# A change to a kernel

A Trainium2 kernel in raw Bass. Each change is traced through the code before it is run; then its result is given, and at the end why.

## The inputs

From the reference program:

~~~python
kernel_name = 'mk_macaron_d1_jaxref_r8_0da64a'
_drawn_inputs = setup_inputs
def setup_inputs(seed: int=0):
    np.random.seed(seed)
    _w = jnp.asarray
    def _L0_attn_setup():
        import jax, jax.numpy as jnp
        import numpy as np
        BATCH, SEQ, D_EMBED, N_HEADS, D_HEAD = (1, 256, 128, 16, 64)
        MASK_VAL = 10000000000.0
        key = jax.random.key(seed)
        ks = jax.random.split(key, 5)
        s = 1.0 / np.sqrt(D_EMBED).astype(np.float32)
        return {'x': jax.random.normal(ks[0], (BATCH, SEQ, D_EMBED), jnp.float32), 'W_Q': jax.random.normal(ks[1], (N_HEADS, D_HEAD, D_EMBED), jnp.float32) * s, 'W_K': jax.random.normal(ks[2], (N_HEADS, D_HEAD, D_EMBED), jnp.float32) * s, 'W_V': jax.random.normal(ks[3], (N_HEADS, D_HEAD, D_EMBED), jnp.float32) * s, 'W_O': jax.random.normal(ks[4], (N_HEADS, D_EMBED, D_HEAD), jnp.float32) * s}
    _L0_attn_in = _L0_attn_setup()
    def _L0_ffn_setup():
        import jax, jax.numpy as jnp
        import numpy as np
        NEG_INF = jnp.float32(-1000000000.0)
        def _router(x, Wr, br, top_k=2):
            logits = jnp.einsum('bsd,de->bse', x, Wr) + br
            _, top_idx = jax.lax.top_k(logits, top_k)
            num_experts = logits.shape[-1]
            mask = jnp.any(top_idx[..., None] == jnp.arange(num_experts), axis=-2)
            sparse_logits = jnp.where(mask, logits, NEG_INF)
            weights = jax.nn.softmax(sparse_logits, axis=-1)
            return (weights, top_idx, mask)
        key = jax.random.key(seed)
        ks = jax.random.split(key, 8)
        B, S, D, E, H = (4, 256, 128, 8, 512)
        sd = 1.0 / np.sqrt(D)
        sh = 1.0 / np.sqrt(H)
        x = jax.random.normal(ks[0], (B, S, D), dtype=jnp.float32)
        Wr = jax.random.normal(ks[1], (D, E), dtype=jnp.float32) * sd
        br = jnp.zeros((E,), dtype=jnp.float32)
        W1 = jax.random.normal(ks[2], (E, D, H), dtype=jnp.float32) * sd
        b1 = jnp.zeros((E, H), dtype=jnp.float32)
        W2 = jax.random.normal(ks[3], (E, H, D), dtype=jnp.float32) * sh
        b2 = jnp.zeros((E, D), dtype=jnp.float32)
        return {'x': x, 'Wr': Wr, 'br': br, 'W1': W1, 'b1': b1, 'W2': W2, 'b2': b2}
    _L0_ffn_in = _L0_ffn_setup()
    _d = {'L0_attn_x': _L0_attn_in['x'], 'L0_attn_W_Q': _L0_attn_in['W_Q'], 'L0_attn_W_K': _L0_attn_in['W_K'], 'L0_attn_W_V': _L0_attn_in['W_V'], 'L0_attn_W_O': _L0_attn_in['W_O'], 'L0_ffn_Wr': _L0_ffn_in['Wr'], 'L0_ffn_br': _L0_ffn_in['br'], 'L0_ffn_W1': _L0_ffn_in['W1'], 'L0_ffn_b1': _L0_ffn_in['b1'], 'L0_ffn_W2': _L0_ffn_in['W2'], 'L0_ffn_b2': _L0_ffn_in['b2']}
    _x0 = _d['L0_attn_x']
    _d['L0_attn_x'] = jax.random.normal(jax.random.fold_in(jax.random.key(seed), 1), (8, 512, 128), dtype=_x0.dtype)
    del _x0
    return _d
def setup_inputs(seed=0):
    import zlib
    import numpy as np
    out = dict(_drawn_inputs(seed))
    spreads = {'L0_ffn_br': (0.0, 0.1), 'L0_ffn_b1': (0.0, 0.1), 'L0_ffn_b2': (0.0, 0.1)}
    factors = {}
    for name, (base, spread) in spreads.items():
        noise = np.random.default_rng([zlib.crc32(name.encode()), seed]).standard_normal(out[name].shape)
        drawn = base * np.exp(spread * noise) if base else spread * noise
        out[name] = jnp.asarray(drawn.astype(out[name].dtype))
    for name, factor in factors.items():
        out[name] = (out[name] * factor).astype(out[name].dtype)
    return out
~~~

## The kernel

This version passes the check below. Parts that the changes do not touch are left out, as marked.

~~~python
import concourse.bass as bass
from concourse import mybir
from contextlib import ExitStack
def macaron_block_kernel(
    nc: bass.Bass,
    x: bass.AP,
    w_q: bass.AP,
    w_k: bass.AP,
    w_v: bass.AP,
    w_o: bass.AP,
    w_r: bass.AP,
    b_r: bass.AP,
# ... lines 13 to 17 left out
):
# ... lines 19 to 25 left out
    P = 128
    BATCH, SEQ, D = x.shape
# ... lines 28 to 33 left out
    EXPERTS, _, HIDDEN = w_1.shape
# ... lines 35 to 39 left out
    R = 2
    TS = R * P
    ROW = D + 16
    TOK, BEST, GATE1, STEP = range(D, D + 4)
    EARLY = 8
    NTS = [0, (TOP * TOKENS + EXPERTS * (TS - 1)) // TS]
    def full_tiles(batches):
        return -(-(TOP * batches * SEQ - EXPERTS * (TS - 1)) // TS)
    def whole_by(batches):
        return -(-(TOP * batches * SEQ - EARLY * P - EXPERTS * (TS - 1)) // TS)
    SEEN = range(3, 7)
    ORDERED = whole_by(SEEN[-1])
    UNITS_LEFT = (TOP * TOKENS - EARLY * P + EXPERTS * (P - 1)) // P
    LATE_HALVES = EXPERTS + 1 if (UNITS_LEFT - EXPERTS) % 2 else EXPERTS
    LAST_FULL = (UNITS_LEFT - LATE_HALVES) // 2 - ORDERED
    FIRST_NEEDED = EXPERTS - 2
    LAST_KINDS = [0] * FIRST_NEEDED + [1] * FIRST_NEEDED + [1] * (LATE_HALVES - FIRST_NEEDED) + [0] * (LAST_FULL - FIRST_NEEDED)
    HALVES = [1] * EARLY + [0] * ORDERED + LAST_KINDS
    NTS[0] = len(HALVES)
    FIRST = [0, NTS[0]]
    RESULTS = [sum(P if h else TS for h in HALVES[:n]) for n in range(NTS[0] + 1)]
    assert TOP * 2 * SEQ - EXPERTS * (P - 1) > (EARLY - 1) * P and whole_by(SEEN[0]) > 0
    LANDED = {0: 2, EARLY: SEEN[0], **{EARLY + whole_by(b - 1): b for b in SEEN[1:]}, EARLY + ORDERED: BATCH}
    def half(f, n):
        return f == 0 and HALVES[n] == 1
    def halved(c):
        return c < NTS[0] and HALVES[c] == 1
    def side(f, n):
        return (n + (1 - f) * (NTS[0] - 1)) % 2
    def ring_slot(c):
        return c % RING[0] if c < NTS[0] else (c - NTS[0]) % RING[1]
    def last_user(c):
        return max([b for b in range(c) if ring_slot(b) == ring_slot(c)], default=None)
    def landed(c):
        return 16 * sum(ring_slot(b) == ring_slot(c) for b in range(c + 1))
    def splits(c):
        return sum(not half(0, n) for n in range(min(c, NTS[0]))) + max(0, c - NTS[0])
    UNITS = [(0, range(0, 2)), (0, range(2, 5)), (0, range(5, BATCH)), *((1, range(b, b + 1)) for b in range(BATCH))]
    U1 = 3
    TABLES = [[(0, EARLY, range(0, 2)), (EARLY, EARLY + ORDERED, range(2, SEEN[-1])), (EARLY + ORDERED, NTS[0], range(SEEN[-1], BATCH))],
              [(0, full_tiles(6), range(0, 6)), (full_tiles(6), full_tiles(7), range(6, 7)), (full_tiles(7), NTS[1], range(7, BATCH))]]
    TURNS = [(), ()]
    FIRST_DONE = TABLES[0][2][0] + 2 * FIRST_NEEDED
    assert SEQ == 2 * TS and FIRST_DONE < NTS[0]
    def done_after(b):
# ... lines 85 to 97 stand in the diff
            return ctx.enter_context(nc.sbuf_tensor(name, shape, dt))
        def sem(name):
            return ctx.enter_context(nc.semaphore(name))
        ident = sb("ident", [P, P])
        causal = sb("causal", [P, SEQ])
        before_bf = sb("before_bf", [P, P], bf16)
        ones_bf = sb("ones_bf", [P, P], bf16)
        ones = sb("ones", [P, P])
        wq_hi, wk_hi, wv_hi = (sb(f"w{n}_hi", [D, PAIRS * P], fp32r) for n in "qkv")
        wq_lo, wk_lo, wv_lo = (sb(f"w{n}_lo", [D, PAIRS * P], fp32r) for n in "qkv")
        wo_t = sb("wo_t", [P, PAIRS * D])
        w2_sb = sb("w2_sb", [P, EXPERTS * CHUNKS * D])
        b1_t = sb("b1_t", [P, EXPERTS * CHUNKS])
        b2_bc = sb("b2_bc", [P, EXPERTS, D])
        wr_sb = sb("wr_sb", [D, EXPERTS])
        br_bc = sb("br_bc", [P, EXPERTS])
        xg = [sb(f"xg{i}", [P, R * ROW])[:, :] for i in range(RING[1])]
        w1_raw = [sb(f"w1_raw{i}", [D, HIDDEN])[:, :] for i in range(RING[1])]
        xr1 = [sb(f"xr1_{i}", [P, QT, ROW])[:, :, :] for i in range(2)]
        xh = [sb(f"xh{i}", [D, P]) for i in range(2)]
        y_sb = [sb(f"y_sb{i}", [P, R, D]) for i in range(YRING)]
        class Lots:
            def __init__(self, name, columns):
                self.columns, self.used = columns, 0
                self.t = sb(name, [P, columns])
            def __call__(self, columns):
                self.used += columns
                assert self.used <= self.columns
                return self.t[:, self.used - columns:self.used]
        xs = sb("xs", [P, TILES, D])
        lot = Lots("arena", 11776)
        xr0 = lot(TILES * ROW).rearrange("p (t d) -> p t d", t=TILES)
        b2g = [[lot(R * D).rearrange("p (r d) -> p r d", r=R) for i in range(4)]]
        lot.used = 0
        b2g.append([lot(R * D).rearrange("p (r d) -> p r d", r=R) for i in range(4)])
        lot.used = 0
        P_COL = [0, P, 3 * P, 6 * P]
        PT_COL = [0, 4 * P, 7 * P, 9 * P]
        probs = [[lot(10 * P) for h in range(2)] for i in range(2)]
        probs_t = lot(20 * P)
        v_sb = [lot(QT * 4 * P).rearrange("p (k m) -> p k m", k=QT) for i in range(2)]
        lot.used -= 2 * QT * 4 * P
        behind_h_t = lot.used + 2 * CHUNKS * TS
        h_t = [lot(CHUNKS * TS).rearrange("p (k m) -> p k m", k=CHUNKS) for i in range(2)]
        free = [*range(4 * R * D, behind_h_t - 2 * CHUNKS * TS, SEQ), *range(behind_h_t, lot.columns - SEQ + 1, SEQ)]
# ... lines 143 to 265 left out
        psum = ctx.enter_context(nc.psum_tensor("psum", [P, 8, 512], fp32))
        bank = [psum[:, i, :] for i in range(8)]
        x_loaded = [sem(f"x_loaded{u}") for u in range(U1)]
# ... lines 269 to 284 left out
        logits_ps = sem("logits_ps")
        logits_taken = sem("logits_taken")
# ... lines 287 to 295 left out
        there_ready = sem("there_ready")
# ... lines 297 to 299 left out
        order_ps = sem("order_ps")
        hits_ready = sem("hits_ready")
        facts_ps = sem("facts_ps")
        tabled = sem("tabled")
# ... lines 304 to 365 left out
        def starts_table(f, n):
            return n in [n0 for n0, _, _ in TABLES[f]]
        def table_of(f, n):
            return [n0 <= n < n1 for n0, n1, _ in TABLES[f]].index(True)
        def tables(f, t):
            return f * len(TABLES[0]) + t + 1
# ... lines 372 to 380 left out
        def first_unit(g):
            return [g in batches for _, batches in UNITS[:U1]].index(True)
        def rows_of(u):
            f, batches = UNITS[u]
            return xr1[batches[0] % 2] if f else xr0[:, unit_tiles(u), :]
# ... lines 386 to 391 left out
        XT_BANK, AUX = bank[2], bank[3]
# ... lines 393 to 396 left out
        RANKS0, FACTS0 = AUX[:, 0:64], AUX[:, 64:64 + 2 * LAST]
# ... lines 398 to 408 left out
        def route_step(b):
            return 5 if b + 1 < BATCH else 4
        def counted(i):
            b, s = divmod(i, PAIRS)
            if s == 0 and b >= 2:
                return b - 2
            return BATCH - 2 if i == STEPS - 2 else None
        TURN_STEP, PUT_STEP, JOIN_STEP = 4, 4, 5
        KEY_STEP, ORDER_STEP, LIST_STEP = 2, 3, 5
        def prob_tile(i, h, t):
            return probs[i % 2][h][:, P_COL[t]:P_COL[t] + (t + 1) * P]
        block = ctx.enter_context(nc.Block())
        @block.sync
        def _(sp):
            def blank_rows(f, row):
                rows = x_slots[f][bass.ds(row, TS), :].rearrange("(p r) d -> p (r d)", r=R)
                return sp.dma_start(rows, blank[:, :])
            x_tiles = x_rows.rearrange("(t p) d -> p t d", p=P)
            for u in range(U1):
                sp.dma_start(xs[:, unit_tiles(u), :], x_tiles[:, unit_tiles(u), :]).then_inc(x_loaded[u], 16)
            sp.dma_start(wq_nat, w_q.rearrange("(j a) h e -> (a h) j e", a=2)).then_inc(w_loaded, 16)
            sp.dma_start(wk_nat, w_k.rearrange("(j a) h e -> (a h) j e", a=2)).then_inc(w_loaded, 16)
            sp.dma_start(wv_nat, w_v.rearrange("(j a) h e -> (a h) j e", a=2)).then_inc(w_loaded, 16)
            sp.dma_start(wo_nat, w_o.rearrange("a e h -> e a h")).then_inc(w_loaded, 16)
            sp.dma_start(b2_bc[:, :, :], b_2.rearrange("(o e) d -> o e d", o=1).broadcast_to([P, EXPERTS, D])).then_inc(w2_loaded, 16)
            sp.dma_start(w2_sb[:, :].rearrange("p (e d) -> p e d", d=D), w_2.rearrange("e (c p) d -> p (e c) d", p=P)).then_inc(w2_loaded, 16)
            sp.wait_ge(zeros_ready, 1)
            for f in range(2):
                blank_rows(f, SPARE).then_inc(blanked[f], 16)
            def blank_ends(f, first, experts):
                _, values = nc.values_load_multi_w_load_instructions(
                    end_i[f][0:1, first:first + experts], engines=[mybir.EngineType.SP], min_val=0, max_val=SPARE - TS,
                    skip_runtime_bounds_check_because="an expert's rows end a tile before its region's end at the latest")
                for row in values:
                    blank_rows(f, row).then_inc(blanked[f], 16)
            known = {}
            def know(f, n):
                if starts_table(f, n):
                    sp.wait_ge(tabled, tables(f, table_of(f, n)))
                known[f, n] = number_of(mybir.EngineType.SP, row_i[f], n, SPARE), expert(mybir.EngineType.SP, f, n)
            def load_tile(f, n):
                c = FIRST[f] + n
                if (f, n) not in known:
                    know(f, n)
# ... lines 453 to 458 stand in the diff
                    sp.wait_ge(bias_ps, 1)
                elif before is not None and halved(before):
                    sp.wait_ge(up_ps, 2 * (before + 1))
                elif before is not None:
                    sp.wait_ge(w1_lo_ready, splits(before + 1))
                sp.dma_start(w1_raw[ring_slot(c)], w_1[bass.ds(e, 1), :, :].rearrange("o d n -> (o d) n")).then_inc(w1_loaded[ring_slot(c)], 16)
# ... lines 465 to 472 stand in the diff
                            sp.wait_ge(x_put[b], SCATTERED)
                if f == 0 and n in LANDED:
                    puts = TOP * QT * LANDED[n]
                    for j in range(UNDERWAY):
                        sp.wait_ge(x_lane[j], 16 * len(range(j, puts, UNDERWAY)))
                if before is not None:
                    sp.wait_ge(row_taken, before + 1)
                if half(f, n):
                    sp.dma_start(xg[ring_slot(c)][:, 0:ROW], x_slots[f][bass.ds(row, P), :]).then_inc(xg_loaded[ring_slot(c)], 16)
                else:
                    sp.dma_start(xg[ring_slot(c)], x_slots[f][bass.ds(row, TS), :].rearrange("(p r) d -> p (r d)", r=R)).then_inc(xg_loaded[ring_slot(c)], 16)
                if n + 1 < NTS[f] and not starts_table(f, n + 1):
                    know(f, n + 1)
            def store_tile(n):
                sp.wait_ge(y_ready, n + 1)
                r = 1 if half(0, n) else R
                sp.dma_start(y_tiles[RESULTS[n]:RESULTS[n + 1], :].rearrange("(p r) d -> p r d", r=r), y_sb[n % YRING][:, 0:r, :]).then_inc(y_stored[n % YRING], 16)
            def spread_sums(i):
                par = i % 2
                sp.wait_ge(inv_ready, i + 1)
                sp.dma_start(inv_dram[par].rearrange("h q t -> q h t"), inv_sum[par][:, :, :]).then_inc(inv_stored, 16)
                sp.wait_ge(inv_stored, 16 * (i + 1))
                for h in range(2):
                    sp.dma_start(
                        inv_bc[par][h * DH:(h + 1) * DH, :, :],
                        inv_dram[par, h].rearrange("q (o t) -> o q t", o=1).broadcast_to([DH, P, QT]),
                    ).then_inc(inv_loaded[par], 16)
            for n in range(NTS[0]):
                load_tile(0, n)
                if n >= BEHIND:
                    store_tile(n - BEHIND)
            for n in range(NTS[0] - BEHIND, NTS[0]):
                store_tile(n)
            for k in range(TOP):
                sp.dma_start(batch_rows(y_rows, k * BATCH + BATCH - 1),
                             causal[:, 0:P].rearrange("p (o d) -> p o d", o=1).broadcast_to([P, QT, D])).then_inc(rows_zeroed, 16)
            for i in range(STEPS):
                spread_sums(i)
                if STEPS - 4 <= i < STEPS - 4 + RING[1]:
                    load_tile(1, i - (STEPS - 4))
            def fetch_results(b):
                if b == 0 or done_after(b) > done_after(b - 1):
                    for j in range(YRING):
                        sp.wait_ge(y_put[j], R * stored(last_in_place(j, min(done_after(b), DIRECT))))
                for k in range(TOP):
                    sp.dma_start(ye[b][k], batch_rows(y_rows, k * BATCH + b)).then_inc(ye_loaded[b], 16)
# ... lines 519 to 524 left out
            sp.wait_ge(out_stored, 16 * BATCH)
        @block.gpsimd
        def _(pool):
# ... lines 528 to 580 left out
            def put(u, k, t, done):
                f = UNITS[u][0]
                at_tile = unit_tiles(u).start + t
                pool.indirect_dma_start(
                    out=x_slots[f][:, :], out_offset=bass.IndirectOffsetOnAxis(ap=slot[f][:, k, at_tile:at_tile + 1], axis=0),
                    in_=rows_of(u)[:, t, :], in_offset=None).then_inc(done, 16)
# ... lines 587 to 635 left out
            for u in range(U1):
# ... lines 637 to 657 left out
            for i in range(STEPS):
# ... lines 659 to 672 left out
                if b >= 2 and first <= s < first + QT:
                    pool.wait_ge(routed, U1 + b - 1)
                    for k in range(TOP):
                        put(U1 + b - 2, k, s - first, x_put[b - 2])
            pool.wait_ge(routed, U1 + 7)
            for j in range(TOP * QT):
# ... lines 679 to 684 left out
                put(U1 + 6, j % TOP, j // TOP, x_put[6])
            pool.wait_ge(rows_zeroed, 16 * TOP)
            for n in range(DIRECT):
                put_results(n)
                if n == LAST_PUT_AT + 6:
# ... lines 690 to 692 left out
                if n == LAST_PUT_AT:
                    pool.wait_ge(routed, U1 + 8)
                for j in range(TOP * QT):
                    if n == LAST_PUT_AT + max(j // 2, j - 3):
                        put(U1 + 7, j % TOP, j // TOP, x_put[7])
        @block.scalar
        def _(act):
# ... lines 700 to 734 left out
                act.activation(w1_hi[side(f, n)][:, :], w1_raw[ring_slot(c)], ACT.Copy).then_inc(w1_hi_ready, 1)
            def high_x(f, n):
                c = FIRST[f] + n
                act.wait_ge(xgt_ps, c + 1)
                wait(act, up_ps, 2 * (c - 1))
                if half(f, n):
                    act.activation(xh[side(f, n)][:, :], XT_BANK[:, 0:P], ACT.Copy).then_inc(xg_hi_ready, 1)
                else:
                    act.activation(xg_hi[side(f, n)][:, :], XT_BANK[:, 0:TS], ACT.Copy).then_inc(xg_hi_ready, 1)
            known = {}
            def relu(f, n):
                c = FIRST[f] + n
                rows = P if half(f, n) else TS
                if starts_table(f, n):
                    act.wait_ge(tabled, tables(f, table_of(f, n)))
                e = expert(mybir.EngineType.Activation, f, n)
                known[n] = e
                wait(act, y_ps, c - 1)
                for k in range(CHUNKS):
                    if k % 2 == 0:
                        act.wait_ge(up_ps, 2 * c + k // 2 + 1)
                    ins = act.activation(h_t[side(f, n)][:, k, 0:rows], H_BANKS[side(f, n)][k // 2][:, k % 2 * rows:(k % 2 + 1) * rows], ACT.Relu,
                                         bias=b1_t[:, bass.ds(e * CHUNKS + k, 1)])
                    if k % 2 == 1:
                        ins.then_inc(h_ready, 1)
            def weigh_bias(n):
                act.wait_ge(row_taken, FIRST[1] + n + 1)
                act.wait_ge(y_ready, FIRST[1] + n - 3)
                for r in range(R):
                    ins = act.activation(b2g[1][n % 4][:, r, :], b2_bc[:, bass.ds(known[n], 1), :].rearrange("p o d -> p (o d)"), ACT.Copy,
                                         scale=gate[n % 4][:, r:r + 1])
                ins.then_inc(b2_ready, 1)
            width_of_last = len(UNITS[U1 - 1][1]) * QT
            def experts(f):
                for n in range(f, NTS[f]):
                    turning = n + 1 in TURNS[f]
                    if not turning and n + 1 < NTS[f]:
                        high_x(f, n + 1)
                    relu(f, n)
                    if f == 1:
                        weigh_bias(n)
                    if f == 0 and n < width_of_last:
                        normalise_tile(TILES - width_of_last + n)
                    if turning:
                        high_w(f, n + 1)
# ... lines 780 to 788 stand in the diff
            def take_q(i):
                act.wait_ge(qk_ps, 2 * i + 2)
                wait(act, s_ps, S_USES * (i - 1))
                act.activation(q_hi[i % 2][:, :], Q_BANK, ACT.Copy).then_inc(q_hi_ready, 1)
            def take_k(i):
                act.wait_ge(qk_ps, 2 * i + 1)
                act.activation(k_hi[i % 2][:, :], K_BANK, ACT.Copy).then_inc(k_hi_ready, 1)
            def take_v(c, ring):
                act.wait_ge(v_ps, c + 1)
                wait(act, z_ps, V_PAIRS * (c // QT - 1))
                act.activation(v_sb[c // QT % 2][:, c % QT, :], ring, ACT.Copy).then_inc(v_ready, 1)
            def exps(i, use, tiles):
                act.wait_ge(max_ready, S_USES * i + use + 1)
                for t in tiles:
                    for h in range(2):
                        ins = act.activation(prob_tile(i, h, t), prob_tile(i, h, t), ACT.Exp, scale=-1.0,
                                             bias=neg_max[i % 2][:, h, t:t + 1], accum_out=row_sum[i % 2][:, h, t:t + 1])
                ins.then_inc(exp_done, 1)
            def transposed(i):
                wait(act, z_ps, i)
                for g in (0, 2, 3):
                    act.wait_ge(pt_ps, PT_USES * i + g + 1)
                    act.activation(four_turned(g), turned_bank(i, g), ACT.Copy).then_inc(pt_act, 1)
            def attention():
                take_k(0)
                take_q(0)
                for c in range(QT - 1):
                    take_v(c, (RING_A, RING_B)[c % 2])
                for i in range(STEPS):
                    b, s = divmod(i, PAIRS)
                    if i == STEPS - 1:
                        act.wait_ge(s_ps, S_USES * (STEPS - 1))
                        high_w(1, 0)
                    if i > 0:
                        transposed(i - 1)
                    if i == STEPS - 1:
                        high_x(1, 0)
                    exps(i, 0, [3])
                    if i + 1 < STEPS:
                        take_k(i + 1)
                        take_q(i + 1)
                    exps(i, 1, [2])
                    if s == TURN_STEP and b + 1 < BATCH:
                        take_for_attention(b + 1, RING_A)
                    if s == route_step(b) and b > 0:
# ... lines 834 to 836 left out
                    if counted(i) is not None:
                        take_gates(U1 + counted(i))
# ... lines 839 to 876 left out
        def _(dve):
# ... lines 878 to 890 left out
            def finish(work):
                for _ in work:
                    pass
# ... lines 894 to 955 left out
            def take_logits(u, source):
# ... lines 957 to 959 left out
                if UNITS[u][0] == 0:
# ... lines 961 to 963 left out
                    dve.tensor_tensor(logit[:, 0:w, :], raw[:, 0:w, :], per_expert(br_bc[:, :], u), ALU.add).then_inc(logits_taken, 1)
                else:
                    dve.tensor_tensor(logit[:, 0:w, :], source[:, 0:w * EXPERTS].rearrange("p (t e) -> p t e", e=EXPERTS),
                                      per_expert(br_bc[:, :], u), ALU.add).then_inc(logits_taken, 1)
            def choose(u):
                w = width(u)
                rows = rows_of(u)
                dve.wait_ge(logits_taken, u + 1)
# ... lines 972 to 995 left out
            def weigh(u):
                w = width(u)
                rows = rows_of(u)
# ... lines 999 to 1011 left out
            def place_rows(u, source):
                f, batches = UNITS[u]
                w = width(u)
                rows = rows_of(u)
# ... lines 1016 to 1050 left out
            def seek_tiles(t):
                last = t == len(TABLES[1]) - 1
# ... lines 1053 to 1081 left out
            def order_tiles(t, source):
                n0, n1, _ = TABLES[1][t]
                w = n1 - n0
                dve.wait_ge(order_ps, t + 1)
                step = mark(dve.tensor_copy(chosen[:, :], source[:, 0:1]))
                yield
                after(step)
                for i in range(3):
                    ins = dve.tensor_scalar(hits[:, i, 0:w], tile_no[:, 0:w], chosen[:, 0:1], facts_there[:, i:i + 1],
                                            ALU.is_equal, ALU.mult)
                ins.then_inc(hits_ready, 1)
                yield
                if t + 1 < len(TABLES[1]):
                    step = mark(dve.scalar_tensor_tensor(out=chosen[:, :], in0=chosen[:, :], scalar=float(w), in1=there[:, :],
                                                         op0=ALU.is_lt, op1=ALU.mult))
                    yield
                    after(step)
                    step = mark(dve.tensor_tensor(todo[:, :], todo[:, :], chosen[:, :], ALU.subtract))
                    yield
                    after(step)
            def write_table(f, t, fact):
                n0, n1, _ = TABLES[f][t]
# ... lines 1104 to 1117 left out
                dve.tensor_scalar(e_i[f][:, cols], e_i[f][:, cols], float(EXPERTS - 1), None, ALU.min).then_inc(tabled, 1)
                yield
            def write_second(t, source):
                n0, n1, _ = TABLES[1][t]
                dve.wait_ge(facts_ps, t + 1)
                yield from write_table(1, t, [source[:, 8 + i * NTS[1]:8 + i * NTS[1] + n1 - n0] for i in range(3)])
            def write_first(t):
                n0, n1, _ = TABLES[0][t]
# ... lines 1126 to 1322 left out
            def take_row(f, n, work=()):
                c = FIRST[f] + n
                tall = 1 if half(f, n) else R
                if starts_table(f, n):
                    dve.wait_ge(tabled, tables(f, table_of(f, n)))
# ... lines 1328 to 1386 left out
                                                   scalar=gate[n % 4][:, r:r + 1], in1=b2g[f][n % 4][:, r, :],
                                                   op0=ALU.mult, op1=ALU.add)
                ins.then_inc(y_ready, 1)
            def split_for_attention(b):
                dve.wait_ge(xn_hi_ready, b + 1)
                dve.tensor_tensor(xn_lo[b % 2][:, :], RING_A, xn_hi[b % 2][:, :].bitcast(fp32),
                                  ALU.subtract).then_inc(xn_lo_ready, 1)
            def experts(f):
                if f == 0:
                    work = whole_tiles()
                    take_row(f, 0)
                else:
                    work = last_unit()
                for n in range(f, NTS[f]):
                    turning = n + 1 in TURNS[f]
                    pace = 3 if f == 0 and n <= WHOLE_AT else 1
                    combining = f == 1 and n >= COMBINE_AT
                    among = work if f == 1 and not combining or f == 0 and n > NORM_AT else ()
                    if not combining:
                        go_on(work, pace)
                    if n >= 2 and n not in TURNS[f]:
                        take_y(f, n - 2, among)
                    if combining and n == COMBINE_AT + 1 or f == 1 and n == NTS[1] - 1:
                        go_on(work)
                    if turning:
                        take_y(f, n - 1)
                    if not combining:
                        go_on(work, pace)
                    if f == 0 and n == WHOLE_AT:
                        finish(work)
                    if f == 0 and n == WHOLE_AT + 1:
                        finish(whole_ranks())
                    if f == 0 and n == WHOLE_AT + 3:
                        finish(write_first(1))
                        work = last_tiles()
                    if f == 0 and n == LAST_AT:
                        finish(work)
                    if f == 0 and n == LAST_AT + 1:
                        work = last_ranks()
                    if f == 0 and n == LAST_AT + 3:
                        finish(work)
                    if f == 0 and n == LAST_AT + 4:
                        finish(write_first(2))
                        work = find_all()
# ... lines 1431 to 1458 stand in the diff
                    if turning:
                        low_w(f, n + 1)
                    if n + 1 < NTS[f]:
                        low_x(f, n + 1)
                        among = work if f == 1 and not combining or f == 0 and n >= NORM_AT else ()
                        go_on(among)
                        take_row(f, n + 1, among)
                    if combining and n + 1 != DIRECT + 1:
                        go_on(work)
                    elif pace > 1:
                        go_on(work, pace)
                    go_on(among)
                    if f == 1 and n + 1 >= DIRECT and n + 1 < NTS[1]:
                        holding = hold(n + 1)
                        finish(holding)
                    if n + 2 < NTS[f] and n + 2 not in TURNS[f]:
                        low_w(f, n + 2)
                    go_on(among)
                take_y(f, NTS[f] - 2)
                if f == 0:
                    finish(work)
                    split_for_attention(0)
                else:
                    go_on(work, 2)
                take_y(f, NTS[f] - 1)
                if f == 1:
                    finish(work)
            def split_q(i):
                dve.wait_ge(q_hi_ready, i + 1)
                dve.tensor_tensor(q_lo[i % 2][:, :], Q_BANK, q_hi[i % 2][:, :].bitcast(fp32), ALU.subtract).then_inc(qk_lo_ready, 1)
            def split_k(i):
                dve.wait_ge(k_hi_ready, i + 1)
                dve.tensor_tensor(k_lo[i % 2][:, :], K_BANK, k_hi[i % 2][:, :].bitcast(fp32), ALU.subtract).then_inc(qk_lo_ready, 1)
            def maxima(i, use, tiles):
                dve.wait_ge(s_ps, S_USES * i + use + 1)
                wait(dve, exp_done, S_USES * (i - 1))
                wait(dve, pt_ps, PT_USES * (i - 1))
                for t in tiles:
                    for h in range(2):
                        ins = dve.tensor_tensor_reduce(out=prob_tile(i, h, t), in0=score_tile(t, h), in1=causal[:, SEQ - (t + 1) * P:SEQ],
                                                       scale=-1.0, scalar=-2.0 * MASKED, op0=ALU.add, op1=ALU.min,
                                                       accum_out=neg_max[i % 2][:, h, t:t + 1])
                ins.then_inc(max_ready, 1)
            def invert(i):
# ... lines 1503 to 1525 left out
            def combine(b):
                if b == BATCH - 1:
                    dve.wait_ge(direct_ps, 1)
                    link(dve.tensor_tensor(batch_of(b), batch_of(b), AUX.rearrange("p (t d) -> p t d", t=QT), ALU.add))
# ... lines 1530 to 1576 left out
            def attention():
# ... lines 1578 to 1580 left out
                for i in range(STEPS):
# ... lines 1582 to 1598 left out
                    if i == STEPS - 2:
                        finish(work)
# ... lines 1601 to 1607 left out
                    if s == 0 and b > 0:
                        work = next_measures(b)
                        if b >= 2:
                            work = chain_of(place_rows(U1 + b - 2, RING_A), work)
                    if b > 0 and s == route_step(b) + 1:
                        finish(work)
                        take_logits(U1 + b - 1, RING_A)
                        work = choose(U1 + b - 1)
                    if b == BATCH - 1 and s == KEY_STEP:
                        finish(compare_tiles(0, RING_A))
                    if b == BATCH - 1 and s == ORDER_STEP:
                        finish(order_tiles(0, RING_A))
                    if b == BATCH - 1 and s == LIST_STEP:
                        finish(write_second(0, RING_A[:, P:]))
# ... lines 1622 to 1624 left out
                    if i == STEPS - 2:
                        work = place_rows(U1 + BATCH - 2, RING_A)
# ... lines 1627 to 1629 left out
                    if s == route_step(b) + 2 and b + 1 < BATCH:
                        finish(work)
                invert(STEPS - 1)
                transposed(STEPS - 1, 1)
                finish(work)
                transposed(STEPS - 1, 4)
                finish(seek_tiles(1))
# ... lines 1637 to 1640 left out
                finish(compare_tiles(1, AUX))
# ... lines 1642 to 1684 left out
            dve.scalar_tensor_tensor(out=wr_centred[:, :], in0=AUX[:, 3 * P:3 * P + EXPERTS], scalar=-1.0 / D, in1=wr_sb[:, :],
                                     op0=ALU.mult, op1=ALU.add).then_inc(centred, 1)
            finish(unit_measures(0))
            finish(unit_moments(0, 0))
# ... lines 1689 to 1691 left out
            finish(place_unit(0))
# ... lines 1693 to 1695 left out
            finish(split_some(0, 3))
            take_logits(2, LOGIT_BANKS[2])
            finish(choose(2))
# ... lines 1699 to 1705 left out
        def _(pe):
            def transpose_rows(g, rows, dst):
                if g >= BATCH:
                    pe.wait_ge(xr_ready, g + 1)
                for t in range(QT):
                    ins = pe.transpose(dst[:, t * P:(t + 1) * P], rows[:, t, 0:D], ident[:, :])
                ins.then_inc(xrt_ps, 1)
            def logits(g, dst, col, weights=wr_sb):
                pe.wait_ge(xt_taken, g + 1)
                for t in range(QT):
                    to = col + t * EXPERTS
                    ins = pe.matmul(dst[:, to:to + EXPERTS], xt[g % 2][:, t * P:(t + 1) * P], weights[:, :], start=True, stop=True)
                ins.then_inc(logits_ps, 1)
# ... lines 1719 to 1722 left out
            def first_logits(g):
                logits(g, LOGIT_BANKS[first_unit(g)], g * QT * EXPERTS, wr_centred)
# ... lines 1725 to 1740 left out
            def order_tiles(t, dst):
                pe.wait_ge(there_ready, t + 1)
                pe.matmul(dst[:, 0:1], later_bf[:, :], ones_bf[:, 0:1], start=True, stop=True).then_inc(order_ps, 1)
# ... lines 1744 to 1761 left out
            def list_first(t):
                n0, n1, _ = TABLES[0][t]
# ... lines 1764 to 1829 left out
                                        start=(k == 0), stop=(k == CHUNKS - 1))
                ins.then_inc(y_ps, 1)
            def add_directly(n):
                pe.wait_ge(hold_ready, n - DIRECT + 1)
                pe.wait_ge(y_ready, FIRST[1] + n + 1)
                for r in range(R):
                    for t in range(QT):
                        ins = pe.matmul(AUX[:, t * D:(t + 1) * D], holds[n - DIRECT][r][:, t * P:(t + 1) * P], y_sb[n % YRING][:, r, :],
                                        start=(n == DIRECT and r == 0 and t == 0), stop=(n + 1 == NTS[1] and r + 1 == R), skip_group_check=True)
                if n + 1 == NTS[1]:
                    ins.then_inc(direct_ps, 1)
            known = {}
            def know(f, n):
                if starts_table(f, n):
                    pe.wait_ge(tabled, tables(f, table_of(f, n)))
                known[f, n] = expert(mybir.EngineType.PE, f, n)
            def turn_for_attention(b):
                pe.wait_ge(xa_ready, b + 1)
                for t in range(QT):
                    ins = pe.transpose(RING_A[:, t * P:(t + 1) * P], xa[b % 2][:, t, :], ident[:, :])
                ins.then_inc(xat_ps, 1)
            def experts(f):
                if f == 0:
                    transpose_x(f, 0)
                    know(f, 0)
                for n in range(f, NTS[f]):
                    turning = n + 1 in TURNS[f]
                    if not turning and n + 1 < NTS[f]:
                        transpose_x(f, n + 1)
                    up(f, n)
                    if f == 1 and n == 1:
                        project_out(STEPS - 1)
                    if f == 1 and n == 2:
                        pe.wait_ge(o_added, BATCH)
                    if n >= 1:
                        down(f, n - 1)
                    if turning:
                        transpose_x(f, n + 1)
                    if f == 0 and n == WHOLE_AT:
                        order_whole()
                    if f == 0 and n == WHOLE_AT + 2:
                        list_first(1)
                    if f == 0 and n == LAST_AT:
                        order_last()
                    if f == 0 and n == LAST_AT + 3:
# ... lines 1875 to 1897 stand in the diff
                down(f, NTS[f] - 1)
                if f == 1:
                    for n in range(DIRECT, NTS[1]):
                        add_directly(n)
            def project_k(i):
                b = i // PAIRS
                if i % PAIRS == 0:
                    pe.wait_ge(xn_lo_ready, b + 1)
                split_matmul(K_BANK, wk_hi[:, pair_cols(i)], wk_lo[:, pair_cols(i)], xn_hi[b % 2][:, :], xn_lo[b % 2][:, :]).then_inc(qk_ps, 1)
            def project_q(i):
                b = i // PAIRS
                split_matmul(Q_BANK, wq_hi[:, pair_cols(i)], wq_lo[:, pair_cols(i)], xn_hi[b % 2][:, :], xn_lo[b % 2][:, :]).then_inc(qk_ps, 1)
            def project_v(c, ring):
                first = c // V_PAIRS * V_PAIRS
                b = first // PAIRS
                if c % PAIRS == 0:
                    pe.wait_ge(xn_lo_ready, b + 1)
                rows = slice(c % QT * P, (c % QT + 1) * P)
                cols = slice(pair_cols(first).start, pair_cols(first).start + V_PAIRS * P)
                split_matmul(ring, xn_hi[b % 2][:, rows], xn_lo[b % 2][:, rows], wv_hi[:, cols], wv_lo[:, cols]).then_inc(v_ps, 1)
            def scores(i, t):
                tile = slice(t * P, (t + 1) * P)
                for n, (k, q) in enumerate(((k_lo, q_hi), (k_hi, q_lo), (k_hi, q_hi))):
                    k, q = k[i % 2], q[i % 2]
                    for h in range(2):
                        m = slice(h * DH, (h + 1) * DH)
                        ins = pe.matmul(score_tile(t, h), k[m, tile], q[m, 0:(t + 1) * P], start=(n == 0), stop=(n == 2))
                return ins
            def ring_a_taken(i):
                b, s = divmod(i, PAIRS)
                if s == TURN_STEP and b + 1 < BATCH:
                    pe.wait_ge(xn_lo_ready, b + 2)
                if b > 0 and s == route_step(b):
                    pe.wait_ge(xt_taken, BATCH + b)
                if b > 0 and s == route_step(b) + 1:
                    pe.wait_ge(logits_taken, U1 + b)
                if counted(i) is not None:
                    pe.wait_ge(places_taken, U1 + counted(i) + 1)
                if b == BATCH - 1 and s == KEY_STEP:
                    pe.wait_ge(there_ready, 1)
                if b == BATCH - 1 and s == ORDER_STEP:
                    pe.wait_ge(hits_ready, 1)
                if b == BATCH - 1 and s == LIST_STEP:
                    pe.wait_ge(tabled, tables(1, 0))
# ... lines 1942 to 1982 left out
            def attention():
# ... lines 1984 to 1989 left out
                for i in range(STEPS):
# ... lines 1991 to 2017 left out
                    if b > 0 and s == route_step(b):
                        transpose_rows(BATCH + b - 1, rows_of(U1 + b - 1), RING_A)
                    if b == BATCH - 1 and s == LIST_STEP:
                        list_tiles(0, RING_A[:, P:])
                    if b > 0 and s == route_step(b) + 1:
                        logits(BATCH + b - 1, RING_A, 0)
                    if counted(i) is not None:
                        count(U1 + counted(i), RING_A)
                    if b == BATCH - 1 and s == KEY_STEP:
                        spread_keys(0, RING_A)
                    if b == BATCH - 1 and s == ORDER_STEP:
                        order_tiles(0, RING_A)
# ... lines 2030 to 2037 left out
                spread_keys(1, AUX)
# ... lines 2039 to 2046 left out
            pe.matmul(AUX[:, 3 * P:3 * P + EXPERTS], ones[:, :], wr_sb[:, :], start=True, stop=True).then_inc(centre_ps, 1)
# ... lines 2048 to 2077 left out
            pe.wait_ge(logits_taken, U1)
            pe.wait_ge(router_w_loaded, 32)
            prepare_bias()
            pe.wait_ge(places_taken, U1)
# ... lines 2082 to 2108 left out
~~~

## The check

Each version is built for the chip and then run in the instruction-level simulator with its race detector on. The run must end, and the outputs must be finite and agree with the reference within bounds. A version can fail by a data race, a semaphore race, a deadlock, NaN or inf, wrong values, a read of memory that it has not written, or a refusal by the build. The simulator fills memory that was never written with NaN and refuses most reads of bytes that still belong to an earlier tile.

## Change 1, to the kernel above

~~~diff
--- before.py
+++ after.py
@@ -85,13 +85,14 @@
         return max(TABLES[1][-1][0] + EXPERTS, (TOP * (b + 1) * SEQ + EXPERTS * (TS - 1)) // TS)
     DIRECT = NTS[1] - 2
     assert done_after(BATCH - 2) <= DIRECT
+    BLANK_BEHIND = {TABLES[1][-1][0] - 2: (0, 4), TABLES[1][-1][0] - 1: (4, 4)}
     RING, YRING = [5, 3], 12
     BEHIND = 5
     UNDERWAY = 8
     BLANK_AT = EARLY + 4
     WHOLE_AT, LAST_AT, NORM_AT = 1, 9, NTS[0] - 6
     FETCH_AT, COMBINE_AT = 34, 34
-    LAST_PUT_AT = 9
+    LAST_PUT_AT = 10
     ctx = ExitStack()
     with ctx:
         def sb(name, shape, dt=fp32):
@@ -453,6 +454,9 @@
                 row, e = known[f, n]
                 if f == 0 and 0 <= n - BLANK_AT < EXPERTS:
                     blank_ends(0, n - BLANK_AT, 1)
+                if f == 1 and n in BLANK_BEHIND:
+                    sp.wait_ge(tabled, tables(1, len(TABLES[1]) - 1))
+                    blank_ends(1, *BLANK_BEHIND[n])
                 before = last_user(c)
                 if before is None and c >= RING[1]:
                     sp.wait_ge(wt_ps, 8)
@@ -465,8 +469,6 @@
                 if starts_table(f, n):
                     t = table_of(f, n)
                     if t == len(TABLES[f]) - 1:
-                        if f == 1:
-                            blank_ends(1, 0, EXPERTS)
                         sp.wait_ge(blanked[f], 16 * (EXPERTS + 1))
                     if f == 1:
                         for b in TABLES[f][t][2]:
@@ -780,9 +782,9 @@
                         high_x(f, n + 1)
                     if n + 2 < NTS[f] and n + 2 not in TURNS[f]:
                         high_w(f, n + 2)
-                    if f == 1 and n == 4:
+                    if f == 1 and n == 5:
                         take_rows(15, AUX)
-                    if f == 1 and n == 8:
+                    if f == 1 and n == 10:
                         take_gates(U1 + 7)
                 if f == 0:
                     take_for_attention(0, RING_A)
@@ -1431,28 +1433,28 @@
                     if f == 0 and n == NORM_AT:
                         finish(work)
                         work = first_norm()
-                    if f == 1 and n == 2:
-                        finish(order_tiles(1, AUX[:, P:]))
-                    if f == 1 and n == 3:
-                        finish(write_second(1, AUX[:, 2 * P:]))
+                    if f == 1 and n == 4:
                         finish(work)
-                    if f == 1 and n == 6:
+                    if f == 1 and n == 7:
                         take_logits(U1 + 7, AUX)
                         work = choose(U1 + 7)
                     if f == 1 and n == 8:
+                        finish(order_tiles(1, AUX[:, P:]))
+                    if f == 1 and n == 10:
+                        finish(write_second(1, AUX[:, 2 * P:]))
                         finish(work)
-                    if f == 1 and n == 9:
+                    if f == 1 and n == 11:
                         work = place_rows(U1 + 7, AUX)
-                    if f == 1 and n == 10:
+                    if f == 1 and n == 12:
                         finish(work)
                         work = seek_tiles(2)
-                    if f == 1 and n == 11:
+                    if f == 1 and n == 13:
                         finish(work)
-                    if f == 1 and n == 12:
+                    if f == 1 and n == 14:
                         finish(compare_tiles(2, AUX))
-                    if f == 1 and n == 13:
+                    if f == 1 and n == 15:
                         finish(order_tiles(2, AUX[:, P:]))
-                    if f == 1 and n == 14:
+                    if f == 1 and n == 16:
                         finish(write_second(2, AUX[:, 2 * P:]))
                     if f == 1 and n == COMBINE_AT:
                         work = combine_all()
@@ -1875,23 +1877,23 @@
                         list_first(2)
                     if n + 1 < NTS[f]:
                         know(f, n + 1)
-                    if f == 1 and n == 1:
+                    if f == 1 and n == 5:
+                        transpose_rows(15, rows_of(U1 + 7), AUX)
+                    if f == 1 and n == 6:
+                        logits(15, AUX, 0)
+                    if f == 1 and n == 7:
+                        pe.wait_ge(logits_taken, U1 + 8)
                         order_tiles(1, AUX[:, P:])
-                    if f == 1 and n == 2:
+                    if f == 1 and n == 9:
                         list_tiles(1, AUX[:, 2 * P:])
-                    if f == 1 and n == 4:
+                    if f == 1 and n == 10:
                         pe.wait_ge(tabled, tables(1, 1))
-                        transpose_rows(15, rows_of(U1 + 7), AUX)
-                    if f == 1 and n == 5:
-                        logits(15, AUX, 0)
-                    if f == 1 and n == 8:
-                        pe.wait_ge(logits_taken, U1 + 8)
                         count(U1 + 7, AUX)
-                    if f == 1 and n == 11:
+                    if f == 1 and n == 13:
                         spread_keys(2, AUX)
-                    if f == 1 and n == 12:
+                    if f == 1 and n == 14:
                         order_tiles(2, AUX[:, P:])
-                    if f == 1 and n == 13:
+                    if f == 1 and n == 15:
                         list_tiles(2, AUX[:, 2 * P:])
                 if f == 0:
                     turn_for_attention(0)
~~~

### Trace

1. Hunks in order.
 - `BLANK_BEHIND` added, `LAST_PUT_AT` 9→10: Pool put schedule and tile numbers.
 - SP `load_tile`: for two f=1 tiles, a wait on `tabled` and `blank_ends(1, first, 4)` (reads `end_i[1]`, writes `x_slots[1]`, increments `blanked[1]`).
 - SP: the eight-expert `blank_ends` at the last table's start removed.
 - ACT: `take_rows(15, AUX)` 4→5, `take_gates(U1+7)` 8→10.
 - DVE: order(1) 2→8, write(1) 3→10, last-unit finish 3→4, logits 6→7, choose finish 8→10, place 9→11, seek(2) 10→12, table 2's chain +2.
 - PE: order(1) 1→7, list(1) 2→9, transposes 4→5, logits 5→6, count 8→10, table 2 +2. The `logits_taken` wait moves in front of order(1), and the `tabled` wait in front of count. All of it is on bank 3 (AUX).

2. Numbers. TOKENS = 4096, TS = 256. `NTS[1]` = (8192+2040)//256 = 39. `full_tiles(6)` = ceil(4104/256) = 17 and `full_tiles(7)` = ceil(5128/256) = 21. Tables of f=1 are 0–16, 17–20 and 21–38. `tables(1,0..2)` = 4, 5, 6. `BLANK_BEHIND` = {19: (0,4), 20: (4,4)}. DIRECT = 37.

3. Blank count. `blanked[1]` gets one spare blank plus 4 + 4, so 9 × 16 = 144. The wait at tile 21 is `16 * (EXPERTS + 1)` = 144, and loads run in order 19, 20, 21. The count is full at the wait, with no intermediate threshold.

4. Does tile 19's new wait for `tabled` ≥ 6 block SP for ever? With `RING[1]` = 3, loads up to 18 are already issued. `write_second(2)` is DVE trip 16. It needs `facts_ps` 3 from PE trip 15, which has done `transpose_x(16)`, `up(15)`, `down(14)`. ACT in trip 15 touches weights of tile 17 and x of 16. Nobody up to there needs tile 19; its first uses are `high_w(19)` and `low_w(19)` in trip 17. DVE passes trip 16 unaided, so SP goes on.

5. Is `end_i[1]` final at tile 19? The former call stood behind `know(1,21)`, which waits for `tabled` ≥ 6. The new one states `sp.wait_ge(tabled, tables(1, len(TABLES[1]) - 1))`, again 6. Tile 20 follows it on SP. The values are the same ones.

6. Can blanks of [end, end+256) hit loads now in flight or rows being put? Tiles 17–20 come from table 1, whose count `full_tiles(7)` is a lower bound on whole tiles by batch 6, so their rows lie below each expert's end. Batch 7's puts also lie below the final end. The blanks' message says rows end a tile before the region's end. The ranges are disjoint. The first readers of blanked rows, tiles from 21, wait for 144.

7. Deadline of table 1, now written at DVE trip 10. Its first reader is tile 17: SP's `know(1,17)` blocks for it after `row_taken` of tile 14, PE's `know` of 17 is in trip 16, and DVE's `take_row(17)` in trip 16. Trip 10 needs nothing from tile 17. Table 2 at trip 16 serves tile 21, first known by PE in trip 20. Both have slack.

8. AUX, first use: PE trip 5 transposes overwrite the whole bank and no longer wait for `tabled`. Was that wait the only guard of `compare_tiles(1, AUX)`'s read? DVE issues that read before `experts(1)`, and PE's `up(1,5)` needs DVE's later low parts of tile 5, made in DVE trips 3 and 4. VectorE is strict FIFO by the Trainium skill's TensorE page. `transpose_rows` also waits for `xr_ready` ≥ 16, produced by the last unit's work, finished at DVE trip 4. Ordered twice over.

9. Order(1)'s operands across the new gap. `there` is in SBUF, and PE waits `there_ready` ≥ 2. Its next writer is `seek_tiles(2)`, which starts at trip 12. `place_rows(U1+7)` and `seek_tiles(2)`, which could alter state, start at 11 and 12, after write(1) at 10. Now choose(U1+7) is under way while order(1) runs. Its body is left out; the printed one writes `chosen`, `hits`, `todo`, `there`, and no printed line of choosing names those.

10. AUX chain by hand.
 - PE 5 transposes; ACT 5 `take_rows` after relu(5), whose `up(5)` PE issued earlier.
 - PE 6 logits waits `xt_taken` ≥ 16, so ACT's read is over.
 - DVE 7 reads the logits and increments `logits_taken` to 11; PE 7 waits for U1+8 = 11, then writes AUX[:,128]. No same-bank overlap of PE with DVE.
 - DVE 8 waits `order_ps` 2, copies column 128, then increments `hits_ready`.
 - PE 9 lists into AUX from 256; its wait is in left-out lines, and the copy precedes the hits on DVE.
 - DVE 10 waits `facts_ps` 2, writes the table; `tabled` = 5.
 - PE 10 waits for 5, then counts.
 Each handover has a semaphore.

11. Could PE 10's wait for `tabled` 5 hang? DVE 10 needs `take_y(8)` (PE 9) and facts (PE 9). No cycle. The count needs choose's output; DVE finishes choose in trip 8, before write(1). ACT's `take_gates` and PE's count are both at 10, the same distance as 8/8 before.

12. From count on, the chain is old +2: count 10, place 11, seek 12, finish 13, spread 13, compare 14, order PE 14/DVE 15, list PE 15/DVE 16. Relative order is unchanged, so the left-out waits see the same sequence.

13. Last unit's finish 3→4. PE trip 2 waits `o_added` ≥ 8 before `down(1)`, and DVE's `take_y(1)` in trip 3 needs that. The finish at the end of trip 3 came after `take_y(1)` even before, so `o_added` must come from earlier on DVE. The `go_on` calls are unchanged; removed order(1) at trip 2 did not advance `work`.

14. Pool. After `put_results(10)` it waits `routed` ≥ 11, made by the place work finished at DVE 12. Puts fall at n = 10, 10, 11, 11, 12, 12, 13, 14. `put_results(14)` needs y of tile 14, taken in DVE trip 16. SP waits for `x_put[7]` only at tile 21, whose rows are needed in trip 20. `y_sb` has 12 slots: tile 22's write needs put 10, which waits only until trip 12. The lines at `LAST_PUT_AT + 6` = 16 are left out.

15. Weighing. No fault appears in the printed lines. The riskiest new access is PE's `order_tiles(1, AUX[:, P:])` into a bank holding fresh logits, closed by `pe.wait_ge(logits_taken, U1 + 8)`. Next is the early blanking, closed by the `tabled` wait and the 144 count. Remaining doubt is scratch shared by choose with order(1), whose lines are left out. The forecast is a pass.

Verdict before the run: it passes the check (chance of passing: 82 in 100).

### Result

The version passed the check. It also gave the right result on a Trainium2 chip.

## Why change 1 passed

A near version failed with a data race:

~~~text
PsumBankConflict: PSUM bank conflict (core 0): DVE READ(psum) and the earlier PE WRITE(psum) both use PSUM bank 3, partitions 0-31, and nothing orders them: the earlier instruction is PE instruction #5413 and engine DVE is only synchronized with PE instructions through #5412.
Prior Instruction I-22570 :  PE Matmult wait:S[there_ready]>=2 out=[dt.float32@psum_set+1664:[[4096, 128], [1, 1]]] in=[dt.bfloat16@ones_bf_set:[[128, 128], [1, 1]], dt.bfloat16@later_bf_set:[[128, 128], [1, 128]]] start_tensor_calc=True stop_tensor_calc=True tile_size=(128, 128) tile_position=(0, 0)  update:S[order_ps]++1
[cut]
~~~

From that version to this one:

~~~diff
--- before.py
+++ after.py
@@ -1882,9 +1882,11 @@
                     if f == 1 and n == 6:
                         logits(15, AUX, 0)
+                    if f == 1 and n == 7:
+                        pe.wait_ge(logits_taken, U1 + 8)
                         order_tiles(1, AUX[:, P:])
                     if f == 1 and n == 9:
                         list_tiles(1, AUX[:, 2 * P:])
                     if f == 1 and n == 10:
-                        pe.wait_ge(logits_taken, U1 + 8)
+                        pe.wait_ge(tabled, tables(1, 1))
                         count(U1 + 7, AUX)
                     if f == 1 and n == 13:
~~~

The change puts `order_tiles(1, AUX[:, P:])` behind `logits(15, AUX, 0)`, both in bank 3. `order_tiles` waits only for `there_ready` ≥ 2, raised long before. `take_logits(U1 + 7, AUX)` reads the bank on DVE in trip 7. What keeps PE out is `pe.wait_ge(logits_taken, U1 + 8)`: unit 10's increment makes 11, and it is attached to the read itself.

In the near version `order_tiles` stood in the n == 6 block, and that wait came only before `count` at n == 10. The refused PE #5413 waits on `there_ready` ≥ 2, writes psum+1664 (3 × 512 + 128, AUX column 128) and increments `order_ps`. DVE was synchronized only through #5412, likely the last logits matmul. The DVE read is likely that of `take_logits`; the message does not name its instruction.

Disjoint columns do not help: the PSUM page's rule is bank × quadrant. After the wait the order column is written, and `dve.wait_ge(order_ps, t + 1)` guards its reader. `pe.wait_ge(tabled, tables(1, 1))` then holds `count` until the facts, which `write_second` takes from AUX column 264 on, are read. The near version had no such wait there, though no run reported a race at that place.

The trace in hindsight. The forecast was right. Step 10 decided it: logits at PE 6, DVE's read at 7 raising `logits_taken` to 11, PE's wait for 11 before AUX[:,128]. Step 15 named the same access and line as the riskiest. Step 7 is false in "SP's `know(1,17)` blocks for it after `row_taken` of tile 14": `know` runs at the start of `load_tile(1, 17)`, before that wait; the last `row_taken` wait passed is tile 16's load, for tile 13. The slack claimed there remains. Step 9 is false where it lists `there` among the tensors that the printed `order_tiles` writes: the code writes `chosen`, `hits` and `todo`, and only reads `there`. It also does not check `later_bf`, the operand that PE's matmul reads. Step 13 puts the former finish "at the end of trip 3"; it stood in the middle, after `take_y(1)` and before `low_x` and `take_row`. Step 9 rested on the left-out body of `choose`, step 10 in part on the left-out wait of `list_tiles`, step 6 on unprinted tile selection. The pass settles these doubts for the tested run only; other routings are not run.

To carry over. When a PE write is moved behind another one in the same PSUM bank × quadrant, check that the new write and the other engine's read of the earlier result are ordered, even where the columns differ.
